# First full version: depthwise convolution, two batch norms, prototype gating and expert mixing as three hand-synchronised phases on five engines

A Trainium2 kernel in raw Bass, reviewed for correctness before it was run.

## The reference

~~~python
import numpy as np
import jax
import jax.numpy as jnp
def _softmax(x, axis=-1):
    return jax.nn.softmax(x, axis=axis)
def _gelu(x):
    return jax.nn.gelu(x, approximate=True)
def _silu(x):
    return jax.nn.silu(x)
def _sigmoid(x):
    return jax.nn.sigmoid(x)
def _layernorm(x, axis=-1, eps=1e-5):
    m = jnp.mean(x, axis=axis, keepdims=True)
    v = jnp.var(x, axis=axis, keepdims=True)
    return (x - m) / jnp.sqrt(v + eps)
def _scatter_add(tgt, idx, src, axis=0):
    return tgt.at[idx].add(src)
def _segment_sum(src, seg, n):
    return jax.ops.segment_sum(src, seg, n)
kernel_name = 'mk_conv_seq_d1_conv_nchw256_fca91c'
def setup_inputs(seed: int = 0):
    np.random.seed(seed)
    _w = jnp.asarray
    def _rec_inputs():
        import jax
        import jax.numpy as jnp
        _gk = jax.random.key(seed)
        x = -0.0002091 + 1 * jax.random.normal(jax.random.fold_in(_gk, 1), (32, 256, 56, 56), jnp.float32)
        return x
    x = _rec_inputs()
    def _L0_conv_setup():
        import jax, jax.numpy as jnp
        import numpy as np
        N, C, H, W = (32, 256, 56, 56)
        COUT = 256
        E = 4
        D = 64
        EPS = 1e-05
        def _batchnorm(x, scale, bias):
            m = jnp.mean(x, axis=(0, 2, 3), keepdims=True)
            v = jnp.var(x, axis=(0, 2, 3), keepdims=True)
            xn = (x - m) * jax.lax.rsqrt(v + EPS)
            return xn * scale[None, :, None, None] + bias[None, :, None, None]
        key = jax.random.key(seed)
        ks = jax.random.split(key, 8)
        x = jax.random.normal(ks[0], (N, C, H, W), dtype=jnp.float32)
        dw_w = jax.random.normal(ks[1], (C, 1, 3, 3), dtype=jnp.float32) * 0.1
        bn1_scale = jnp.ones((C,), jnp.float32)
        bn1_bias = jnp.zeros((C,), jnp.float32)
        proj_w = jax.random.normal(ks[2], (D, C), dtype=jnp.float32) * 0.05
        proj_b = jnp.zeros((D,), jnp.float32)
        prototypes = jax.random.normal(ks[3], (E, D), dtype=jnp.float32) * 0.02
        gamma = jnp.array(1.0, jnp.float32)
        expert_w = jax.random.normal(ks[4], (E, COUT, C), dtype=jnp.float32) * 0.05
        bn2_scale = jnp.ones((COUT,), jnp.float32)
        bn2_bias = jnp.zeros((COUT,), jnp.float32)
        return {'x': x, 'dw_w': dw_w, 'bn1_scale': bn1_scale, 'bn1_bias': bn1_bias, 'proj_w': proj_w, 'proj_b': proj_b, 'prototypes': prototypes, 'gamma': gamma, 'expert_w': expert_w, 'bn2_scale': bn2_scale, 'bn2_bias': bn2_bias}
    _L0_conv_all = _L0_conv_setup()
    _L0_conv_in = {k: v for k, v in _L0_conv_all.items() if k in ('dw_w', 'bn1_scale', 'bn1_bias', 'proj_w', 'proj_b', 'prototypes', 'gamma', 'expert_w', 'bn2_scale', 'bn2_bias', )}
    del _L0_conv_all
    return {
        "x": x,
        "L0_conv_dw_w": _L0_conv_in["dw_w"],
        "L0_conv_bn1_scale": _L0_conv_in["bn1_scale"],
        "L0_conv_bn1_bias": _L0_conv_in["bn1_bias"],
        "L0_conv_proj_w": _L0_conv_in["proj_w"],
        "L0_conv_proj_b": _L0_conv_in["proj_b"],
        "L0_conv_prototypes": _L0_conv_in["prototypes"],
        "L0_conv_gamma": _L0_conv_in["gamma"],
        "L0_conv_expert_w": _L0_conv_in["expert_w"],
        "L0_conv_bn2_scale": _L0_conv_in["bn2_scale"],
        "L0_conv_bn2_bias": _L0_conv_in["bn2_bias"],
    }
def reference(x, L0_conv_dw_w, L0_conv_bn1_scale, L0_conv_bn1_bias, L0_conv_proj_w, L0_conv_proj_b, L0_conv_prototypes, L0_conv_gamma, L0_conv_expert_w, L0_conv_bn2_scale, L0_conv_bn2_bias):
    import jax
    import jax.numpy as jnp
    def _L0_conv_ref(x, dw_w, bn1_scale, bn1_bias, proj_w, proj_b, prototypes, gamma, expert_w, bn2_scale, bn2_bias):
        import jax, jax.numpy as jnp
        import numpy as np
        N, C, H, W = (32, 256, 56, 56)
        COUT = 256
        E = 4
        D = 64
        EPS = 1e-05
        def _batchnorm(x, scale, bias):
            m = jnp.mean(x, axis=(0, 2, 3), keepdims=True)
            v = jnp.var(x, axis=(0, 2, 3), keepdims=True)
            xn = (x - m) * jax.lax.rsqrt(v + EPS)
            return xn * scale[None, :, None, None] + bias[None, :, None, None]
        residual = x
        y = jax.lax.conv_general_dilated(x, dw_w, window_strides=(1, 1), padding=((1, 1), (1, 1)), feature_group_count=C, dimension_numbers=('NCHW', 'OIHW', 'NCHW'))
        y = jax.nn.relu(_batchnorm(y, bn1_scale, bn1_bias))
        q = jnp.einsum('nchw,dc->ndhw', y, proj_w) + proj_b[None, :, None, None]
        q_norm2 = jnp.sum(q * q, axis=1)
        p_norm2 = jnp.sum(prototypes * prototypes, axis=1)
        qp = jnp.einsum('ndhw,ed->nehw', q, prototypes)
        dist2 = q_norm2[:, None] + p_norm2[None, :, None, None] - 2.0 * qp
        weights = jax.nn.softmax(-jnp.abs(gamma) * dist2, axis=1)
        expert_out = jnp.einsum('nchw,eoc->neohw', y, expert_w)
        mixed = jnp.einsum('neohw,nehw->nohw', expert_out, weights)
        out = jax.nn.relu(_batchnorm(mixed, bn2_scale, bn2_bias) + residual)
        return out
    def _gn(v, G=32, eps=1e-5):
        B_, C_, H_, W_ = v.shape
        g = v.reshape(B_, G, C_ // G, H_, W_)
        m = jnp.mean(g, axis=(2, 3, 4), keepdims=True)
        s = jnp.var(g, axis=(2, 3, 4), keepdims=True)
        return ((g - m) / jnp.sqrt(s + eps)).reshape(v.shape)
    def _ln_c(v, eps=1e-6):
        m = jnp.mean(v, axis=1, keepdims=True)
        s = jnp.var(v, axis=1, keepdims=True)
        return (v - m) / jnp.sqrt(s + eps)
    def _ln_t(v, eps=1e-5):
        m = jnp.mean(v, axis=-1, keepdims=True)
        s = jnp.var(v, axis=-1, keepdims=True)
        return (v - m) / jnp.sqrt(s + eps)
    def _to_tokens(v):
        B_, C_, H_, W_ = v.shape
        return v.reshape(B_, C_, H_ * W_).transpose(0, 2, 1)
    def _from_tokens(t, like):
        B_, C_, H_, W_ = like.shape
        return t.transpose(0, 2, 1).reshape(B_, C_, H_, W_)
    x = _L0_conv_ref(x, L0_conv_dw_w, L0_conv_bn1_scale, L0_conv_bn1_bias, L0_conv_proj_w, L0_conv_proj_b, L0_conv_prototypes, L0_conv_gamma, L0_conv_expert_w, L0_conv_bn2_scale, L0_conv_bn2_bias)
    return x
_drawn_inputs = setup_inputs
def setup_inputs(seed=0):
    import zlib
    import numpy as np
    out = dict(_drawn_inputs(seed))
    spreads = {'L0_conv_bn1_scale': (1.0, 0.2),
     'L0_conv_bn1_bias': (0.0, 0.1),
     'L0_conv_proj_b': (0.0, 0.676),
     'L0_conv_bn2_scale': (1.0, 0.2),
     'L0_conv_bn2_bias': (0.0, 0.1)}
    factors = {}
    for name, (base, spread) in spreads.items():
        noise = np.random.default_rng([zlib.crc32(name.encode()), seed]).standard_normal(out[name].shape)
        drawn = base * np.exp(spread * noise) if base else spread * noise
        out[name] = jnp.asarray(drawn.astype(out[name].dtype))
    for name, factor in factors.items():
        out[name] = (out[name] * factor).astype(out[name].dtype)
    return out
~~~

## The kernel

A first version; none has passed the check yet.

The kernel computes the whole block in three streaming phases with explicit semaphores. Phase one splits the nine depthwise taps between TensorE diagonal matmuls and VectorE multiply-adds, stores the result to DRAM and gathers batch statistics. Phase two normalises 512-pixel chunks, forms gates from prototype distances, mixes four experts with split-precision f32r matmuls, transposes back and measures again. Phase three applies the second normalisation, the residual and the ReLU.

~~~python
from contextlib import ExitStack
import concourse.bass as bass
from concourse import mybir
fp32 = mybir.dt.float32
f32r = mybir.dt.float32r
ALU = mybir.AluOpType
ACT = mybir.ActivationFunctionType
AX = mybir.AxisListType
N, C, H, W = 32, 256, 56, 56
E, D, COUT = 4, 64, 256
EPS = 1e-5
P = 128
G = C // P
HW = H * W
PIX = N * HW
UNITS = N * G
RING = 4
ROWS = 8
PARTS = H // ROWS
PE_TAPS = [(0, 0), (-1, 0), (1, 0), (0, -1)]
DVE_TAPS = [(dy, dx) for dy in (-1, 0, 1) for dx in (-1, 0, 1) if (dy, dx) not in PE_TAPS]
TILES = 4
CH = TILES * P
CHUNKS = PIX // CH
SLOTS = 4
BANK = 512
def tap(dy, dx):
    return 3 * (dy + 1) + dx + 1
def span(d, n):
    return max(0, -d), min(n, n - d)
def wait(engine, sem, value):
    if isinstance(value, int) and value <= 0:
        return
    engine.wait_ge(sem, value)
def exists(unit):
    return not isinstance(unit, int) or unit >= 0
def build(nc, x, dw, bn1s, bn1b, projT, projb, proto, protoT, gamma, expT, bn2s, bn2b, out):
    conv = nc.dram_tensor("conv_scratch", (G, P, PIX), fp32, kind="Internal").ap()
    mixd = nc.dram_tensor("mixed_scratch", (G, P, PIX), fp32, kind="Internal").ap()
    x_units = x.rearrange("n (g p) h w -> (n g) p (h w)", g=G)
    out_units = out.rearrange("n (g p) h w -> (n g) p (h w)", g=G)
    conv_units = conv.rearrange("g p (n q) -> n g p q", n=N)
    mix_units = mixd.rearrange("g p (n q) -> n g p q", n=N)
    conv_chunks = conv.rearrange("g p (c q) -> c p g q", q=CH)
    mix_chunks = mixd.rearrange("g p (c q) -> c p g q", q=CH)
    ctx = ExitStack()
    with ctx:
        def sb(name, shape, dt=fp32):
            return ctx.enter_context(nc.sbuf_tensor(name, shape, dt))
        def sem(name):
            return ctx.enter_context(nc.semaphore(name))
        xb = sb("x_ring", [P, RING, HW])
        yb = sb("conv_ring", [P, RING, HW])
        ring = xb[:, :, :].rearrange("p r q -> p (r q)")
        cv = ring[:, 0:SLOTS * G * CH].rearrange("p (s g q) -> p s g q", s=SLOTS, g=G)
        mo = ring[:, SLOTS * G * CH:2 * SLOTS * G * CH].rearrange("p (s g q) -> p s g q", s=SLOTS, g=G)
        y32 = sb("y_full", [P, 2, G, CH])
        yh = sb("y_high", [P, SLOTS, G, CH], f32r)
        yl = sb("y_low", [P, SLOTS, G, CH], f32r)
        wload = yb[:, 0, 0:G * E * COUT].rearrange("p (k n) -> p k n", k=G)
        pload = yb[:, 1, 0:G * 2 * D].rearrange("p (k n) -> p k n", k=G)
        wh = sb("experts_high", [P, G, E * COUT], f32r)
        wl = sb("experts_low", [P, G, E * COUT], f32r)
        ph = sb("proj_high", [P, G, 2 * D], f32r)
        pl = sb("proj_low", [P, G, 2 * D], f32r)
        qq = sb("q_and_square", [P, 2, CH])
        to_dist = sb("to_dist", [P, 32])
        logit_rows = sb("logit_rows", [P, 2, P])
        logit_t = sb("logit_pixels", [P, TILES, 32])
        top = sb("top_logit", [P, TILES])
        centered = sb("centered", [P, 2, TILES, E])
        ex = sb("exps", [P, 2, TILES, E])
        total = sb("exp_sum", [P, TILES])
        inv_total = sb("exp_sum_inverse", [P, TILES])
        gate = sb("gates", [P, 2, TILES, E])
        mix = sb("mix_ring", [P, TILES, COUT])
        ident = sb("identity", [P, P])
        diag = sb("tap_diagonals", [P, G, len(PE_TAPS), P])
        taps = sb("taps", [P, G, 9])
        st1 = sb("stats1_now", [P, RING, PARTS, 6])
        st1_all = sb("stats1", [P, UNITS // RING, RING, PARTS * 6])
        st2 = sb("stats2_now", [P, SLOTS, G, 6])
        st2_all = sb("stats2", [P, CHUNKS // SLOTS, SLOTS, G, 6])
        bnp = sb("bn_params", [P, 4, G])
        mv = sb("mean_var", [P, G, 2])
        var_eps, root_of = sb("var_eps", [P, G]), sb("root_of_var", [P, G])
        inverse, newton = sb("inverse_root", [P, G]), sb("newton", [P, G])
        aff = sb("bn_affine", [P, 2, 2, G])
        qb = sb("proj_bias", [P, 1])
        gam = sb("gamma_signs", [P, 3])
        pro = sb("prototypes", [P, D])
        prosq = sb("prototypes_sq", [P, D])
        pn2 = sb("prototype_norms", [P, 2])
        banks = [ctx.enter_context(nc.psum_tensor(f"bank{i}", [P, BANK], fp32)) for i in range(8)]
        expert_ps = [(banks[0], banks[1]), (banks[2], banks[3])]
        q_ps = banks[4]
        tr_ps = [banks[5], banks[6]]
        params = sem("params_loaded")
        ident_cleared, ident_ready = sem("ident_cleared"), sem("ident_ready")
        cleared, norms_ready, weights_ready = sem("cleared"), sem("norms_ready"), sem("weights_ready")
        x_in = [sem(f"x_loaded{i}") for i in range(RING)]
        part_done, part_copied = sem("conv_part_done"), sem("conv_part_copied")
        conv_ready, conv_measured = sem("conv_ready"), sem("conv_measured")
        conv_out = [sem(f"conv_stored{i}") for i in range(RING)]
        var_ready, root_ready, norm_ready = sem("var_ready"), sem("root_ready"), sem("norm_ready")
        conv_in = [sem(f"conv_loaded{i}") for i in range(SLOTS)]
        y_full, y_high, y_low = sem("y_full"), sem("y_high"), sem("y_low")
        q_done, qq_ready = sem("q_done"), sem("qq_ready")
        dist_done, logits_ready = sem("dist_done"), sem("logits_ready")
        centered_ready, exp_ready, gates_ready = sem("centered_ready"), sem("exp_ready"), sem("gates_ready")
        experts_done, mix_begun, mixed = sem("experts_done"), sem("mix_begun"), sem("mixed")
        transposed, evacuated, mix_measured = sem("transposed"), sem("evacuated"), sem("mix_measured")
        mix_out = [sem(f"mix_stored{i}") for i in range(SLOTS)]
        x_again = [sem(f"x_reloaded{i}") for i in range(RING)]
        mix_in = [sem(f"mix_reloaded{i}") for i in range(RING)]
        summed, out_ready = sem("residual_added"), sem("out_ready")
        out_stored = [sem(f"out_stored{i}") for i in range(RING)]
        block = ctx.enter_context(nc.Block())
        ITS1, ITS2 = UNITS // RING, CHUNKS // SLOTS
        N_PARAM_DMAS = 16
        def staged(engine, its, body):
            body(0, False)
            body(1, False)
            with engine.Fori(2, its - 1) as it:
                body(it, False)
            body(its - 1, True)
        @block.sync
        def _(sp):
            with nc.allow_non_contiguous_dma(reason="small parameters, once"):
                sp.dma_start(taps[:, :, :], dw.rearrange("(g p) t -> p g t", g=G)).then_inc(params, 16)
                sp.dma_start(gam[:, 0:1], gamma.partition_broadcast(P)).then_inc(params, 16)
                for i, v in enumerate((bn1s, bn1b, bn2s, bn2b)):
                    sp.dma_start(bnp[:, i, :], v.rearrange("(g p) -> p g", g=G)).then_inc(params, 16)
                for h in range(2):
                    sp.dma_start(qb[D * h:D * h + D, :], projb.rearrange("(p a) -> p a", a=1)).then_inc(params, 16)
                    sp.dma_start(pload[:, :, D * h:D * h + D],
                                 projT.rearrange("(k p) d -> p k d", k=G)).then_inc(params, 16)
                sp.dma_start(wload, expT.rearrange("(k p) n -> p k n", k=G)).then_inc(params, 16)
                sp.wait_ge(cleared, 1)
                sp.dma_start(to_dist[0:D, 0:E], protoT).then_inc(params, 16)
                for j in range(4):
                    sp.dma_start(pro[32 * j:32 * j + E, :], proto).then_inc(params, 16)
            def load_unit(n, g, slot):
                sp.dma_start(xb[:, slot, :], x_units[n * G + g]).then_inc(x_in[slot], 16)
            for k in range(RING - 1):
                load_unit(k // G, k % G, k)
            def body1(it, last):
                for k in range(RING):
                    u = RING * it + k
                    ahead = k + RING - 1
                    if not (last and ahead >= RING):
                        wait(sp, conv_ready, u)
                        load_unit(2 * it + ahead // G, ahead % G, ahead % RING)
                    sp.wait_ge(conv_ready, u + 1)
                    sp.dma_start(conv_units[2 * it + k // G, k % G], yb[:, k, :]).then_inc(conv_out[k], 16)
            staged(sp, ITS1, body1)
            for k in range(RING):
                sp.wait_ge(conv_out[k], 16 * ITS1)
            def load_chunk(c, slot):
                sp.dma_start(cv[:, slot], conv_chunks[c]).then_inc(conv_in[slot], 16)
            for c in range(SLOTS - 1):
                load_chunk(c, c)
            def body2(it, last):
                for j in range(SLOTS):
                    c = SLOTS * it + j
                    if not (last and j + SLOTS - 1 >= SLOTS):
                        wait(sp, y_full, c)
                        load_chunk(c + SLOTS - 1, (j + SLOTS - 1) % SLOTS)
                    sp.wait_ge(evacuated, c + 1)
                    sp.dma_start(mix_chunks[c], mo[:, j]).then_inc(mix_out[j], 16)
            staged(sp, ITS2, body2)
            for j in range(SLOTS):
                sp.wait_ge(mix_out[j], 16 * ITS2)
            sp.wait_ge(mix_measured, CHUNKS)
            def load_pair(n, g, slot):
                sp.dma_start(xb[:, slot, :], x_units[n * G + g]).then_inc(x_again[slot], 16)
                sp.dma_start(yb[:, slot, :], mix_units[n, g]).then_inc(mix_in[slot], 16)
            for k in range(RING - 1):
                load_pair(k // G, k % G, k)
            def body3(it, last):
                for k in range(RING):
                    u = RING * it + k
                    ahead = k + RING - 1
                    slot = ahead % RING
                    if not (last and ahead >= RING):
                        wait(sp, out_stored[slot], 16 * (it + ahead // RING))
                        load_pair(2 * it + ahead // G, ahead % G, slot)
                    sp.wait_ge(out_ready, u + 1)
                    sp.dma_start(out_units[u], yb[:, k, :]).then_inc(out_stored[k], 16)
            staged(sp, ITS1, body3)
            for k in range(RING):
                sp.wait_ge(out_stored[k], 16 * ITS1)
        @block.gpsimd
        def _(pool):
            nc.gpsimd.memset(ident[:, :], 0.0).then_inc(ident_cleared, 1)
            pool.wait_ge(ident_cleared, 1)
            nc.gpsimd.affine_select(out=ident[:, :], in_=ident[:, :], compare_op=ALU.not_equal, fill=1.0, base=0,
                                    pattern=[[-1, P]], channel_multiplier=1).then_inc(ident_ready, 1)
            def body2(it, last):
                for j in range(SLOTS):
                    c = SLOTS * it + j
                    pool.wait_ge(y_high, c + 1)
                    nc.gpsimd.tensor_tensor(yl[:, j], y32[:, j % 2], yh[:, j].bitcast(fp32),
                                            ALU.subtract).then_inc(y_low, 1)
            staged(pool, ITS2, body2)
        @block.scalar
        def _(act):
            act.wait_ge(params, 16 * N_PARAM_DMAS)
            nc.scalar.activation(prosq[:, :], pro[:, :], ACT.Square, accum_out=pn2[:, 0:1]).then_inc(norms_ready, 1)
            def body1(it, last):
                for k in range(RING):
                    u = RING * it + k
                    wait(act, conv_out[k], 16 * it)
                    wait(act, conv_measured, u - RING + 1)
                    for r in range(PARTS):
                        act.wait_ge(part_done, PARTS * u + r + 1)
                        nc.scalar.activation(yb[:, k, r * ROWS * W:(r + 1) * ROWS * W], banks[r][:, 0:ROWS * W],
                                             ACT.Copy).then_inc(part_copied, 1)
            act.wait_ge(weights_ready, 1)
            staged(act, ITS1, body1)
            def root(n):
                act.wait_ge(var_ready, n + 1)
                nc.scalar.activation(root_of[:, :], var_eps[:, :], ACT.Sqrt).then_inc(root_ready, 1)
            root(0)
            act.wait_ge(norm_ready, 1)
            def relu(c, it, j):
                act.wait_ge(conv_in[j % SLOTS], 16 * (it + 1 + j // SLOTS))
                wait(act, y_low, c - 1)
                for g in range(G):
                    done = nc.scalar.activation(y32[:, j % 2, g], cv[:, j % SLOTS, g], ACT.Relu,
                                                scale=aff[:, 0, 0, g:g + 1], bias=aff[:, 0, 1, g:g + 1])
                done.then_inc(y_full, 1)
            def square(c, j):
                act.wait_ge(q_done, c + 1)
                wait(act, dist_done, c - 1)
                nc.scalar.activation(qq[0:D, j % 2], q_ps[0:D, :], ACT.Identity, bias=qb[0:D, :])
                nc.scalar.activation(qq[D:P, j % 2], q_ps[D:P, :], ACT.Square, bias=qb[D:P, :]).then_inc(qq_ready, 1)
            def logits(c, j):
                act.wait_ge(dist_done, c + 1)
                wait(act, centered_ready, c - 1)
                nc.scalar.activation(logit_rows[:, j % 2], q_ps[:, 0:P], ACT.Identity,
                                     scale=gam[:, 2:3], bias=pn2[:, 1:2]).then_inc(logits_ready, 1)
            def exps(c, j):
                act.wait_ge(centered_ready, c + 1)
                wait(act, gates_ready, c - 1)
                nc.scalar.activation(ex[:, j % 2], centered[:, j % 2], ACT.Exp).then_inc(exp_ready, 1)
            def begin_mix(c, j, t):
                if t == 0:
                    act.wait_ge(gates_ready, c + 1)
                act.wait_ge(experts_done, TILES * c + t + 1)
                wait(act, transposed, TILES * (c - 1) + t + 1)
                nc.scalar.activation(mix[:, t], expert_ps[t % 2][0][:, 0:COUT], ACT.Copy,
                                     scale=gate[:, j % 2, t, 0:1]).then_inc(mix_begun, 1)
            def evacuate(c, it, j):
                act.wait_ge(transposed, TILES * (c + 1))
                wait(act, mix_out[j], 16 * it)
                wait(act, mix_measured, c - SLOTS + 1)
                for g in range(G):
                    done = nc.scalar.activation(mo[:, j, g], tr_ps[g][:, :], ACT.Copy)
                done.then_inc(evacuated, 1)
            relu(0, 0, 0)
            relu(1, 0, 1)
            square(0, 0)
            logits(0, 0)
            exps(0, 0)
            def body2(it, last):
                for j in range(SLOTS):
                    c = SLOTS * it + j
                    begin_mix(c, j, 0)
                    if exists(c - 1):
                        evacuate(c - 1, it if j else it - 1, (j - 1) % SLOTS)
                    if not (last and j + 2 >= SLOTS):
                        relu(c + 2, it, j + 2)
                    more = not (last and j + 1 >= SLOTS)
                    if more:
                        square(c + 1, j + 1)
                    begin_mix(c, j, 1)
                    if more:
                        logits(c + 1, j + 1)
                    begin_mix(c, j, 2)
                    if more:
                        exps(c + 1, j + 1)
                    begin_mix(c, j, 3)
            staged(act, ITS2, body2)
            evacuate(CHUNKS - 1, ITS2 - 1, SLOTS - 1)
            root(1)
            def body3(it, last):
                for k in range(RING):
                    act.wait_ge(summed, RING * it + k + 1)
                    nc.scalar.activation(yb[:, k, :], yb[:, k, :], ACT.Relu,
                                         bias=aff[:, 1, 1, k % G:k % G + 1]).then_inc(out_ready, 1)
            staged(act, ITS1, body3)
        @block.tensor
        def _(pe):
            pe.wait_ge(weights_ready, 1)
            def body1(it, last):
                for k in range(RING):
                    u = RING * it + k
                    pe.wait_ge(x_in[k], 16 * (it + 1))
                    image = xb[:, k, :].rearrange("p (h w) -> p h w", w=W)
                    for r in range(PARTS):
                        wait(pe, part_copied, PARTS * (u - 1) + r + 1)
                        sums = banks[r][:, 0:ROWS * W].rearrange("p (h w) -> p h w", w=W)
                        for i, (dy, dx) in enumerate(PE_TAPS):
                            (h0, h1), (w0, w1) = span(dy, H), span(dx, W)
                            h0, h1 = max(h0, r * ROWS), min(h1, (r + 1) * ROWS)
                            done = nc.tensor.matmul(sums[:, h0 - r * ROWS:h1 - r * ROWS, w0:w1],
                                                    diag[:, k % G, i, :],
                                                    image[:, h0 + dy:h1 + dy, w0 + dx:w1 + dx],
                                                    start=i == 0, stop=i == len(PE_TAPS) - 1)
                        done.then_inc(part_done, 1)
            staged(pe, ITS1, body1)
            def project(c, j):
                pe.wait_ge(y_low, c + 1)
                wait(pe, logits_ready, c)
                passes = [(w, y, k) for k in range(G) for w, y in ((ph, yh), (pl, yh), (ph, yl))]
                for i, (w, y, k) in enumerate(passes):
                    done = nc.tensor.matmul(q_ps[:, :], w[:, k, :], y[:, j % SLOTS, k, :],
                                            start=i == 0, stop=i == len(passes) - 1)
                done.then_inc(q_done, 1)
            def distances(c, j):
                pe.wait_ge(qq_ready, c + 1)
                pixels = qq[:, j % 2, :].rearrange("p (t b q) -> p b t q", t=TILES, q=32)
                for b in range(4):
                    done = nc.tensor.matmul(q_ps[32 * b:32 * b + 32, 0:P], to_dist[:, :], pixels[:, b],
                                            start=True, stop=True)
                done.then_inc(dist_done, 1)
            def experts(c, j, t):
                wait(pe, mixed, TILES * c + t - 1)
                for k in range(G):
                    for y, weights in ((yh, (wh, wl)), (yl, (wh,))):
                        for w in weights:
                            for half in range(2):
                                done = nc.tensor.matmul(
                                    expert_ps[t % 2][half][:, :], y[:, j, k, t * P:(t + 1) * P],
                                    w[:, k, half * BANK:(half + 1) * BANK],
                                    start=k == 0 and y is yh and w is wh, stop=k == G - 1 and y is yl)
                done.then_inc(experts_done, 1)
            def transpose(c, t):
                pe.wait_ge(mixed, TILES * c + t + 1)
                if t == 0:
                    wait(pe, evacuated, c)
                for g in range(G):
                    done = nc.tensor.transpose(tr_ps[g][:, t * P:(t + 1) * P], mix[:, t, g * P:(g + 1) * P],
                                               ident[:, :])
                done.then_inc(transposed, 1)
            pe.wait_ge(norm_ready, 1)
            project(0, 0)
            distances(0, 0)
            def body2(it, last):
                for j in range(SLOTS):
                    c = SLOTS * it + j
                    more = not (last and j + 1 >= SLOTS)
                    experts(c, j, 0)
                    if exists(c - 1):
                        transpose(c - 1, 3)
                    if more:
                        project(c + 1, j + 1)
                    experts(c, j, 1)
                    transpose(c, 0)
                    if more:
                        distances(c + 1, j + 1)
                    experts(c, j, 2)
                    transpose(c, 1)
                    experts(c, j, 3)
                    transpose(c, 2)
            staged(pe, ITS2, body2)
            transpose(CHUNKS - 1, 3)
        @block.vector
        def _(dve):
            nc.vector.memset(pro[:, :], 0.0)
            nc.vector.memset(to_dist[:, :], 0.0)
            nc.vector.memset(to_dist[D:P, 0:E], 1.0).then_inc(cleared, 1)
            dve.wait_ge(params, 16 * N_PARAM_DMAS)
            dve.wait_ge(ident_ready, 1)
            for whole, high, low in ((wload, wh, wl), (pload, ph, pl)):
                nc.vector.tensor_copy(high[:, :, :], whole)
                nc.vector.tensor_tensor(low[:, :, :], whole, high[:, :, :].bitcast(fp32), ALU.subtract)
            nc.vector.tensor_scalar(to_dist[0:D, 0:E], to_dist[0:D, 0:E], -2.0, None, ALU.mult)
            nc.vector.tensor_scalar(gam[:, 1:2], gam[:, 0:1], -1.0, None, ALU.mult)
            nc.vector.tensor_tensor(gam[:, 2:3], gam[:, 0:1], gam[:, 1:2], ALU.min)
            dve.wait_ge(norms_ready, 1)
            nc.vector.tensor_tensor(pn2[:, 1:2], pn2[:, 0:1], gam[:, 2:3], ALU.mult)
            for g in range(G):
                for i, (dy, dx) in enumerate(PE_TAPS):
                    done = nc.vector.tensor_scalar(diag[:, g, i, :], ident[:, :],
                                                   taps[:, g, tap(dy, dx):tap(dy, dx) + 1], None, ALU.mult)
            done.then_inc(weights_ready, 1)
            def body1(it, last):
                for k in range(RING):
                    u = RING * it + k
                    dve.wait_ge(part_copied, PARTS * (u + 1))
                    image = xb[:, k, :].rearrange("p (h w) -> p h w", w=W)
                    sums = yb[:, k, :].rearrange("p (h w) -> p h w", w=W)
                    for dy, dx in DVE_TAPS:
                        (h0, h1), (w0, w1) = span(dy, H), span(dx, W)
                        onto = sums[:, h0:h1, w0:w1]
                        done = nc.vector.scalar_tensor_tensor(
                            out=onto, in0=image[:, h0 + dy:h1 + dy, w0 + dx:w1 + dx],
                            scalar=taps[:, k % G, tap(dy, dx):tap(dy, dx) + 1], in1=onto,
                            op0=ALU.mult, op1=ALU.add)
                    done.then_inc(conv_ready, 1)
                    for r in range(PARTS):
                        done = nc.vector.bn_stats(st1[:, k, r, :], yb[:, k, r * ROWS * W:(r + 1) * ROWS * W])
                    done.then_inc(conv_measured, 1)
                nc.vector.tensor_copy(st1_all[:, it].rearrange("p k s -> p (k s)"),
                                      st1[:, :, :, :].rearrange("p k r s -> p (k r s)"))
            staged(dve, ITS1, body1)
            def normalise(n, stats):
                for g in range(G):
                    nc.vector.bn_aggr(mv[:, g, :], stats(g))
                nc.vector.tensor_scalar(var_eps[:, :], mv[:, :, 1], EPS, None, ALU.add).then_inc(var_ready, 1)
                dve.wait_ge(root_ready, n + 1)
                nc.vector.reciprocal(inverse[:, :], root_of[:, :])
                nc.vector.tensor_tensor(newton[:, :], inverse[:, :], inverse[:, :], ALU.mult)
                nc.vector.tensor_tensor(newton[:, :], newton[:, :], var_eps[:, :], ALU.mult)
                nc.vector.tensor_scalar(newton[:, :], newton[:, :], -0.5, 1.5, ALU.mult, ALU.add)
                nc.vector.tensor_tensor(inverse[:, :], inverse[:, :], newton[:, :], ALU.mult)
                nc.vector.tensor_tensor(aff[:, n, 0], inverse[:, :], bnp[:, 2 * n], ALU.mult)
                nc.vector.tensor_tensor(newton[:, :], mv[:, :, 0], aff[:, n, 0], ALU.mult)
                nc.vector.tensor_tensor(aff[:, n, 1], bnp[:, 2 * n + 1], newton[:, :],
                                        ALU.subtract).then_inc(norm_ready, 1)
            normalise(0, lambda g: st1_all[:, :, :, :].rearrange("p i (n g) s -> p (i n) g s", g=G)[:, :, g])
            def round_y(c, j):
                dve.wait_ge(y_full, c + 1)
                wait(dve, experts_done, TILES * (c - SLOTS + 1))
                nc.vector.tensor_copy(yh[:, j % SLOTS], y32[:, j % 2]).then_inc(y_high, 1)
            def center(c, j):
                dve.wait_ge(logits_ready, c + 1)
                nc.vector.transpose(logit_t[:, :, :].rearrange("p t e -> p (t e)"), logit_rows[:, j % 2])
                nc.vector.tensor_reduce(out=top[:, :], in_=logit_t[:, :, 0:E], axis=AX.X, op=ALU.max)
                nc.vector.tensor_tensor(centered[:, j % 2], logit_t[:, :, 0:E],
                                        top[:, :].unsqueeze(2).broadcast_to([P, TILES, E]),
                                        ALU.subtract).then_inc(centered_ready, 1)
            def gates(c, j):
                dve.wait_ge(exp_ready, c + 1)
                nc.vector.tensor_reduce(out=total[:, :], in_=ex[:, j % 2], axis=AX.X, op=ALU.add)
                nc.vector.reciprocal(inv_total[:, :], total[:, :])
                nc.vector.tensor_tensor(gate[:, j % 2], ex[:, j % 2],
                                        inv_total[:, :].unsqueeze(2).broadcast_to([P, TILES, E]),
                                        ALU.mult).then_inc(gates_ready, 1)
            def mix_tile(c, j, t):
                dve.wait_ge(mix_begun, TILES * c + t + 1)
                for e in range(1, E):
                    done = nc.vector.scalar_tensor_tensor(
                        out=mix[:, t], in0=expert_ps[t % 2][e // 2][:, (e % 2) * COUT:(e % 2 + 1) * COUT],
                        scalar=gate[:, j % 2, t, e:e + 1], in1=mix[:, t], op0=ALU.mult, op1=ALU.add)
                done.then_inc(mixed, 1)
            def measure(c, j):
                dve.wait_ge(evacuated, c + 1)
                for g in range(G):
                    done = nc.vector.bn_stats(st2[:, j, g, :], mo[:, j, g])
                done.then_inc(mix_measured, 1)
            def keep_stats(it):
                nc.vector.tensor_copy(st2_all[:, it].rearrange("p j g s -> p (j g s)"),
                                      st2[:, :, :, :].rearrange("p j g s -> p (j g s)"))
            round_y(0, 0)
            round_y(1, 1)
            center(0, 0)
            gates(0, 0)
            def body2(it, last):
                for j in range(SLOTS):
                    c = SLOTS * it + j
                    more = not (last and j + 1 >= SLOTS)
                    mix_tile(c, j, 0)
                    if not (last and j + 2 >= SLOTS):
                        round_y(c + 2, j + 2)
                    mix_tile(c, j, 1)
                    if exists(c - 1):
                        measure(c - 1, (j - 1) % SLOTS)
                        if j == 0:
                            keep_stats(it - 1)
                    if more:
                        center(c + 1, j + 1)
                    mix_tile(c, j, 2)
                    if more:
                        gates(c + 1, j + 1)
                    mix_tile(c, j, 3)
            staged(dve, ITS2, body2)
            measure(CHUNKS - 1, SLOTS - 1)
            keep_stats(ITS2 - 1)
            normalise(1, lambda g: st2_all[:, :, :, :].rearrange("p i j g s -> p (i j) g s")[:, :, g])
            def body3(it, last):
                for k in range(RING):
                    dve.wait_ge(x_again[k], 16 * (it + 1))
                    dve.wait_ge(mix_in[k], 16 * (it + 1))
                    nc.vector.scalar_tensor_tensor(out=yb[:, k, :], in0=yb[:, k, :],
                                                   scalar=aff[:, 1, 0, k % G:k % G + 1], in1=xb[:, k, :],
                                                   op0=ALU.mult, op1=ALU.add).then_inc(summed, 1)
            staged(dve, ITS1, body3)
def kernel(**inputs):
    import numpy as np
    import concourse.bacc as bacc
    from concourse.bass_utils import run_bass_kernel_spmd
    arr = {k.replace("L0_conv_", ""): np.asarray(v) for k, v in inputs.items()}
    laid = {
        "x": arr["x"],
        "dw": arr["dw_w"].reshape(C, 9),
        "bn1s": arr["bn1_scale"], "bn1b": arr["bn1_bias"],
        "projT": arr["proj_w"].T, "projb": arr["proj_b"],
        "proto": arr["prototypes"], "protoT": arr["prototypes"].T,
        "gamma": arr["gamma"].reshape(1),
        "expT": arr["expert_w"].transpose(2, 0, 1).reshape(C, E * COUT),
        "bn2s": arr["bn2_scale"], "bn2b": arr["bn2_bias"],
    }
    laid = {k: np.ascontiguousarray(v) for k, v in laid.items()}
    nc = bacc.Bacc("TRN2", target_bir_lowering=False, num_devices=1)
    args = [nc.dram_tensor(f"in_{k}", v.shape, mybir.dt.from_np(v.dtype), kind="ExternalInput").ap() for k, v in laid.items()]
    out = nc.dram_tensor("out", (N, COUT, H, W), fp32, kind="ExternalOutput").ap()
    build(nc, *args, out)
    result = run_bass_kernel_spmd(nc, [{f"in_{k}": v for k, v in laid.items()}], core_ids=[0])
    return result.results[0]["out"]
~~~

## The check

The check is the build for the chip, then a run in the instruction-level simulator with its race detector on. The run must end, and the outputs must be finite and agree with the reference within bounds. The ways it can end:

A. it passes
B. a data race: two accesses to the same memory (SBUF, PSUM or DRAM) that nothing orders, a PSUM bank conflict among them
C. a semaphore race: a wait that different increments can meet, or an increment or clear that is not ordered with a wait and can change what the wait sees
D. deadlock or hang: instructions wait on each other for ever, whether the build finds the cycle, the simulator stops, or the run times out
E. NaN or inf turns up in an output or on the way
F. wrong values: finite, but they differ from the reference by more than the check allows
G. a read of memory that was never written or still holds another tile's data, or an access out of bounds
H. the build refuses the kernel: no space, an operand or instruction that the hardware rules do not allow, or a check of the builder such as low-precision accumulation
I. the chip stops the program with an error

## The review, before the run

**Phase 1 rings.** SP reloads the `xb` slot of unit u-1 after `wait(sp, conv_ready, u)`. TensorE's reads of that unit come earlier still, through `part_done` and `part_copied`. ScalarE refills `yb[:, k]` after `conv_out[k] >= 16*it` and `conv_measured >= u-3`, which cover the store and the statistics of unit u-4. Bank r is rewritten after `part_copied >= 7*(u-1)+r+1`. The weights staged in `yb` slots 0 and 1 are consumed before `weights_ready`, which ScalarE awaits first.

**Setup.** The `params` DMAs number 1+1+4+4+1+1+4 = 16, equal to `N_PARAM_DMAS`, and only the total is awaited. The `pro` and `to_dist` DMAs follow `cleared`.

**Phase 2 buffers.**
- `cv`: reload of chunk c+3 waits for `y_full >= c`, so chunk c-1 has been read.
- `y32`: `relu(c)` waits for `y_low >= c-1`, behind both readers of chunk c-2.
- `yh`/`yl`: `round_y` waits for `experts_done >= 4*(c-3)`. Pool inherits that order through `y_high`.
- `q_ps`: `project` waits for `logits_ready >= c`, and `distances` waits for `qq_ready`.
- `expert_ps`: two bank pairs. `experts` waits for `mixed >= 4c+t-1`. VectorE reads only after `mix_begun`, so it never shares a bank with ScalarE.
- `mix`, `tr_ps`, `mo`: ordered by `transposed`, by `evacuated`, and by `mix_out` with `mix_measured`.
- `gate`, `ex`, `centered`, `logit_rows`: two deep, and each overwrite follows the reader of chunk c-2.

**Progress.** Chunks 0 and 1 trace through without a cycle. ScalarE's `relu(c+2)` needs a load that SP issued in step c-1, before SP waits for `evacuated >= c`. VectorE's `measure(c-1)` needs `transpose(c-1,3)`, which TensorE issues right after `experts(c,0)`. The peeled trips 0, 1 and last give every loop the same trips: 16, 49 and 16. Waits at or below zero are skipped only in the integer trips.

**Phase changes.** SP drains every `conv_out` to 256 before the chunk loads. It drains every `mix_out` to 784 and `mix_measured` to 196 before reusing `xb` and `yb`. Phase-three slots wait for `out_stored[slot]` at the right count.

**Semaphores.** Each compute semaphore has one incrementing engine. Each ring DMA semaphore has one transfer in flight.

**Layout.** `pixels[:, b]` puts pixel 128t+32b+q at quadrant b, column 32t+q. The 32x32 block transpose then yields partition 32b+q, tile t. Unused `to_dist` columns are zero, so every row read is defined. The centre tap comes first with `start` and covers all 448 columns. Edge spans match padding 1.

**Space.** SBUF comes to about 196.4 KB per partition before padding. The Trainium skill's SBUF page gives about 208 KiB usable. PSUM uses seven of eight banks.

**Numerics.** The high/low split drops only the low-by-low product. One Newton step repairs the table square root. Statistics cover 224 × 448 = 196 × 512 = 100352 pixels.

**Least trust.** Long VectorE chains, such as `mix_tile` and `normalise`, read their own previous output with no semaphore. The skill's Vector engine page says draining the pipe does not make that safe on silicon. Whether a race detector objects depends on whether it treats one engine's program order as ordering. Pool, the engine whose cores run apart, does get its wait through `ident_cleared`. VectorE is a single in-order queue, so acceptance is more likely than not.

The second doubt is builder strictness. `distances` pairs a flat `[32, 128]` output with a `[128, 4, 32]` moving operand. It also writes to partition 96, which the skill's TensorE page allows. `bn_aggr` receives `[P, 32, 42]` rather than groups of 6. Element counts agree in both cases: 128, and 1344 = 224 × 6.

No ordering or index fault remains after the trace. The residual risk lies in the two doubts above.

A 57%, B 14%, C 2%, D 4%, E 1%, F 6%, G 2%, H 13%, I 1%.

Forecast: A.

## The result

The version failed with a data race.

~~~text
RaceCondition: Single-core race (core 0)
WRITE(to_dist) without proper synchronization with prior op WRITE(to_dist) which is DVE instruction #2, but this WRITE is only synchronized with DVE instructions through #0.
Prior Instruction I-3492 : DVE Memset out=[dt.float32@to_dist_set:[[32, 128], [1, 32]]] mode=Const constant=0 
Current Instruction I-3493 : DVE Memset out=[dt.float32@to_dist_set+2048:[[32, 64], [1, 4]]] mode=Const constant=1065353216  update:S[cleared]++1
~~~

## The repair

A later version passed the same check. Against the failing version:

~~~diff
--- before.py
+++ after.py
@@ -99,6 +99,10 @@
         ident_cleared, ident_ready = sem("ident_cleared"), sem("ident_ready")
         cleared, norms_ready, weights_ready = sem("cleared"), sem("norms_ready"), sem("weights_ready")
         x_in = [sem(f"x_loaded{i}") for i in range(RING)]
+        setup, norm_step = sem("setup_steps"), sem("norm_steps")
+        tap_added, stats1_kept, stats2_kept = sem("tap_added"), sem("stats1_kept"), sem("stats2_kept")
+        turned, top_ready = sem("logits_turned"), sem("top_ready")
+        total_ready, inverse_ready, expert_added = sem("total_ready"), sem("inverse_ready"), sem("expert_added")
         part_done, part_copied = sem("conv_part_done"), sem("conv_part_copied")
         conv_ready, conv_measured = sem("conv_ready"), sem("conv_measured")
         conv_out = [sem(f"conv_stored{i}") for i in range(RING)]
@@ -368,17 +372,22 @@
             transpose(CHUNKS - 1, 3)
         @block.vector
         def _(dve):
+            steps = [0]
+            def then(instruction):
+                instruction.then_inc(setup, 1)
+                steps[0] += 1
+                dve.wait_ge(setup, steps[0])
             nc.vector.memset(pro[:, :], 0.0)
-            nc.vector.memset(to_dist[:, :], 0.0)
+            then(nc.vector.memset(to_dist[:, :], 0.0))
             nc.vector.memset(to_dist[D:P, 0:E], 1.0).then_inc(cleared, 1)
             dve.wait_ge(params, 16 * N_PARAM_DMAS)
             dve.wait_ge(ident_ready, 1)
             for whole, high, low in ((wload, wh, wl), (pload, ph, pl)):
-                nc.vector.tensor_copy(high[:, :, :], whole)
+                then(nc.vector.tensor_copy(high[:, :, :], whole))
                 nc.vector.tensor_tensor(low[:, :, :], whole, high[:, :, :].bitcast(fp32), ALU.subtract)
             nc.vector.tensor_scalar(to_dist[0:D, 0:E], to_dist[0:D, 0:E], -2.0, None, ALU.mult)
-            nc.vector.tensor_scalar(gam[:, 1:2], gam[:, 0:1], -1.0, None, ALU.mult)
-            nc.vector.tensor_tensor(gam[:, 2:3], gam[:, 0:1], gam[:, 1:2], ALU.min)
+            then(nc.vector.tensor_scalar(gam[:, 1:2], gam[:, 0:1], -1.0, None, ALU.mult))
+            then(nc.vector.tensor_tensor(gam[:, 2:3], gam[:, 0:1], gam[:, 1:2], ALU.min))
             dve.wait_ge(norms_ready, 1)
             nc.vector.tensor_tensor(pn2[:, 1:2], pn2[:, 0:1], gam[:, 2:3], ALU.mult)
             for g in range(G):
@@ -392,68 +401,96 @@
                     dve.wait_ge(part_copied, PARTS * (u + 1))
                     image = xb[:, k, :].rearrange("p (h w) -> p h w", w=W)
                     sums = yb[:, k, :].rearrange("p (h w) -> p h w", w=W)
-                    for dy, dx in DVE_TAPS:
+                    for i, (dy, dx) in enumerate(DVE_TAPS):
+                        if i:
+                            dve.wait_ge(tap_added, (len(DVE_TAPS) - 1) * u + i)
                         (h0, h1), (w0, w1) = span(dy, H), span(dx, W)
                         onto = sums[:, h0:h1, w0:w1]
                         done = nc.vector.scalar_tensor_tensor(
                             out=onto, in0=image[:, h0 + dy:h1 + dy, w0 + dx:w1 + dx],
                             scalar=taps[:, k % G, tap(dy, dx):tap(dy, dx) + 1], in1=onto,
                             op0=ALU.mult, op1=ALU.add)
-                    done.then_inc(conv_ready, 1)
+                        done.then_inc(tap_added if i < len(DVE_TAPS) - 1 else conv_ready, 1)
+                    dve.wait_ge(conv_ready, u + 1)
+                    if k == 0:
+                        wait(dve, stats1_kept, it)
                     for r in range(PARTS):
                         done = nc.vector.bn_stats(st1[:, k, r, :], yb[:, k, r * ROWS * W:(r + 1) * ROWS * W])
                     done.then_inc(conv_measured, 1)
+                dve.wait_ge(conv_measured, RING * (it + 1))
                 nc.vector.tensor_copy(st1_all[:, it].rearrange("p k s -> p (k s)"),
-                                      st1[:, :, :, :].rearrange("p k r s -> p (k r s)"))
+                                      st1[:, :, :, :].rearrange("p k r s -> p (k r s)")).then_inc(stats1_kept, 1)
             staged(dve, ITS1, body1)
-            def normalise(n, stats):
+            norm_steps = [0]
+            def step(instruction):
+                instruction.then_inc(norm_step, 1)
+                norm_steps[0] += 1
+                dve.wait_ge(norm_step, norm_steps[0])
+            def normalise(n, stats, kept):
+                dve.wait_ge(kept, ITS1 if n == 0 else ITS2)
                 for g in range(G):
-                    nc.vector.bn_aggr(mv[:, g, :], stats(g))
+                    step(nc.vector.bn_aggr(mv[:, g, :], stats(g)))
                 nc.vector.tensor_scalar(var_eps[:, :], mv[:, :, 1], EPS, None, ALU.add).then_inc(var_ready, 1)
                 dve.wait_ge(root_ready, n + 1)
-                nc.vector.reciprocal(inverse[:, :], root_of[:, :])
-                nc.vector.tensor_tensor(newton[:, :], inverse[:, :], inverse[:, :], ALU.mult)
-                nc.vector.tensor_tensor(newton[:, :], newton[:, :], var_eps[:, :], ALU.mult)
-                nc.vector.tensor_scalar(newton[:, :], newton[:, :], -0.5, 1.5, ALU.mult, ALU.add)
-                nc.vector.tensor_tensor(inverse[:, :], inverse[:, :], newton[:, :], ALU.mult)
-                nc.vector.tensor_tensor(aff[:, n, 0], inverse[:, :], bnp[:, 2 * n], ALU.mult)
-                nc.vector.tensor_tensor(newton[:, :], mv[:, :, 0], aff[:, n, 0], ALU.mult)
+                step(nc.vector.reciprocal(inverse[:, :], root_of[:, :]))
+                step(nc.vector.tensor_tensor(newton[:, :], inverse[:, :], inverse[:, :], ALU.mult))
+                step(nc.vector.tensor_tensor(newton[:, :], newton[:, :], var_eps[:, :], ALU.mult))
+                step(nc.vector.tensor_scalar(newton[:, :], newton[:, :], -0.5, 1.5, ALU.mult, ALU.add))
+                step(nc.vector.tensor_tensor(inverse[:, :], inverse[:, :], newton[:, :], ALU.mult))
+                step(nc.vector.tensor_tensor(aff[:, n, 0], inverse[:, :], bnp[:, 2 * n], ALU.mult))
+                step(nc.vector.tensor_tensor(newton[:, :], mv[:, :, 0], aff[:, n, 0], ALU.mult))
                 nc.vector.tensor_tensor(aff[:, n, 1], bnp[:, 2 * n + 1], newton[:, :],
                                         ALU.subtract).then_inc(norm_ready, 1)
-            normalise(0, lambda g: st1_all[:, :, :, :].rearrange("p i (n g) s -> p (i n) g s", g=G)[:, :, g])
+            normalise(0, lambda g: st1_all[:, :, :, :].rearrange("p i (n g) s -> p (i n) g s", g=G)[:, :, g],
+                      stats1_kept)
             def round_y(c, j):
                 dve.wait_ge(y_full, c + 1)
                 wait(dve, experts_done, TILES * (c - SLOTS + 1))
                 nc.vector.tensor_copy(yh[:, j % SLOTS], y32[:, j % 2]).then_inc(y_high, 1)
             def center(c, j):
                 dve.wait_ge(logits_ready, c + 1)
-                nc.vector.transpose(logit_t[:, :, :].rearrange("p t e -> p (t e)"), logit_rows[:, j % 2])
-                nc.vector.tensor_reduce(out=top[:, :], in_=logit_t[:, :, 0:E], axis=AX.X, op=ALU.max)
+                wait(dve, centered_ready, c)
+                nc.vector.transpose(logit_t[:, :, :].rearrange("p t e -> p (t e)"),
+                                    logit_rows[:, j % 2]).then_inc(turned, 1)
+                dve.wait_ge(turned, c + 1)
+                nc.vector.tensor_reduce(out=top[:, :], in_=logit_t[:, :, 0:E], axis=AX.X,
+                                        op=ALU.max).then_inc(top_ready, 1)
+                dve.wait_ge(top_ready, c + 1)
                 nc.vector.tensor_tensor(centered[:, j % 2], logit_t[:, :, 0:E],
                                         top[:, :].unsqueeze(2).broadcast_to([P, TILES, E]),
                                         ALU.subtract).then_inc(centered_ready, 1)
             def gates(c, j):
                 dve.wait_ge(exp_ready, c + 1)
-                nc.vector.tensor_reduce(out=total[:, :], in_=ex[:, j % 2], axis=AX.X, op=ALU.add)
-                nc.vector.reciprocal(inv_total[:, :], total[:, :])
+                wait(dve, gates_ready, c)
+                nc.vector.tensor_reduce(out=total[:, :], in_=ex[:, j % 2], axis=AX.X,
+                                        op=ALU.add).then_inc(total_ready, 1)
+                dve.wait_ge(total_ready, c + 1)
+                nc.vector.reciprocal(inv_total[:, :], total[:, :]).then_inc(inverse_ready, 1)
+                dve.wait_ge(inverse_ready, c + 1)
+                wait(dve, mixed, TILES * (c - 1))
                 nc.vector.tensor_tensor(gate[:, j % 2], ex[:, j % 2],
                                         inv_total[:, :].unsqueeze(2).broadcast_to([P, TILES, E]),
                                         ALU.mult).then_inc(gates_ready, 1)
             def mix_tile(c, j, t):
                 dve.wait_ge(mix_begun, TILES * c + t + 1)
                 for e in range(1, E):
+                    if e > 1:
+                        dve.wait_ge(expert_added, (E - 2) * (TILES * c + t) + e - 1)
                     done = nc.vector.scalar_tensor_tensor(
                         out=mix[:, t], in0=expert_ps[t % 2][e // 2][:, (e % 2) * COUT:(e % 2 + 1) * COUT],
                         scalar=gate[:, j % 2, t, e:e + 1], in1=mix[:, t], op0=ALU.mult, op1=ALU.add)
-                done.then_inc(mixed, 1)
-            def measure(c, j):
+                    done.then_inc(expert_added if e < E - 1 else mixed, 1)
+            def measure(c, it, j):
                 dve.wait_ge(evacuated, c + 1)
+                if j == 0:
+                    wait(dve, stats2_kept, it)
                 for g in range(G):
                     done = nc.vector.bn_stats(st2[:, j, g, :], mo[:, j, g])
                 done.then_inc(mix_measured, 1)
             def keep_stats(it):
+                dve.wait_ge(mix_measured, SLOTS * (it + 1))
                 nc.vector.tensor_copy(st2_all[:, it].rearrange("p j g s -> p (j g s)"),
-                                      st2[:, :, :, :].rearrange("p j g s -> p (j g s)"))
+                                      st2[:, :, :, :].rearrange("p j g s -> p (j g s)")).then_inc(stats2_kept, 1)
             round_y(0, 0)
             round_y(1, 1)
             center(0, 0)
@@ -467,7 +504,7 @@
                         round_y(c + 2, j + 2)
                     mix_tile(c, j, 1)
                     if exists(c - 1):
-                        measure(c - 1, (j - 1) % SLOTS)
+                        measure(c - 1, it if j else it - 1, (j - 1) % SLOTS)
                         if j == 0:
                             keep_stats(it - 1)
                     if more:
@@ -477,9 +514,10 @@
                         gates(c + 1, j + 1)
                     mix_tile(c, j, 3)
             staged(dve, ITS2, body2)
-            measure(CHUNKS - 1, SLOTS - 1)
+            measure(CHUNKS - 1, ITS2 - 1, SLOTS - 1)
             keep_stats(ITS2 - 1)
-            normalise(1, lambda g: st2_all[:, :, :, :].rearrange("p i j g s -> p (i j) g s")[:, :, g])
+            normalise(1, lambda g: st2_all[:, :, :, :].rearrange("p i j g s -> p (i j) g s")[:, :, g],
+                      stats2_kept)
             def body3(it, last):
                 for k in range(RING):
                     dve.wait_ge(x_again[k], 16 * (it + 1))
~~~

## Which parts matter

Each of these was run through the same check:

- only the part of the repair at lines 102 to 372 (from `part_done, part_copied = sem("conv_part_done"), sem("conv_part_copied"`) of the failing version: failed with a data race ("RaceCondition: Single-core race (core 0) / READ(experts_high) without proper synchronization with prior op WRITE(experts_high) which is DVE instruction #4, but this READ is only synchronized with DVE instructions through #3. / Prior Instruction I-3497 : DVE TensorCopy wait:S[ident_ready]>=1 out=[dt.float32r@experts_high_set:[[2048, 128], [1, 2048]]] in=[dt.float32@conv_ring_set:[[12544, 128], [1, 2048]]] ")
- the repair without its part at lines 377 to 395 (from `nc.vector.tensor_copy(high[:, :, :], whole)`) of the failing version: failed with a data race ("RaceCondition: Single-core race (core 0) / READ(experts_high) without proper synchronization with prior op WRITE(experts_high) which is DVE instruction #4, but this READ is only synchronized with DVE instructions through #3. / Prior Instruction I-3497 : DVE TensorCopy wait:S[ident_ready]>=1 out=[dt.float32r@experts_high_set:[[2048, 128], [1, 2048]]] in=[dt.float32@conv_ring_set:[[12544, 128], [1, 2048]]] ")
- the repair without its part at lines 430 to 438 (from `nc.vector.transpose(logit_t[:, :, :].rearrange("p t e -> p (t e)"), lo`) of the failing version: failed with a data race ("RaceCondition: Single-core race (core 0) / READ(logit_pixels) without proper synchronization with prior op WRITE(logit_pixels) which is DVE instruction #817, but this READ is only synchronized with DVE instructions through #815. / Prior Instruction I-3919 : DVE StreamTranspose wait:S[logits_ready]>=1 out=[dt.float32@logit_pixels_set:[[128, 128], [1, 128]]] in=[dt.float32@logit_rows_set:[[256, 128], [1, 128]]] ")

## Why

**The fault.** The kernel orders engines against each other but does not order VectorE against itself. Dependent VectorE instructions stand one after another with no semaphore between them. The check does not accept VectorE's issue order as ordering.

The first pair to trip it is in the setup:

`nc.vector.memset(to_dist[:, :], 0.0)`
`nc.vector.memset(to_dist[D:P, 0:E], 1.0).then_inc(cleared, 1)`

`memset(pro)` is DVE instruction #1, the full clear of `to_dist` is #2, and the memset of ones is #3. The message shows the ones going to offset 2048, which is 64 rows of 32. They cover 64 partitions and 4 columns, all inside the region that #2 clears, and constant 1065353216 is 1.0f. Instruction #2 increments nothing and VectorE has waited on nothing, so #3 is "only synchronized with DVE instructions through #0". Two overlapping writes have no order.

**The same omission recurs.** Running only the part at lines 102 to 372 adds the semaphores and `then(nc.vector.memset(to_dist[:, :], 0.0))`. The first message disappears and the next one names `experts_high`, written by DVE #4, the first `tensor_copy(high...)`. The read is covered through #3 for a countable reason. Instruction #3 increments `cleared`, SP issues its last five parameter DMAs after that, and VectorE waits for all 16 on `params`. Nothing covers #4 before the subtract reads `high`. The repair without lines 377 to 395 fails with the same text.

The repair without lines 430 to 438 fails on `logit_pixels`, with the transpose as DVE #817. The number can be counted:
- setup has 19 instructions;
- sixteen phase-one trips have 4 × (5 + 7) + 1 = 49 each, 784 in all;
- `normalise(0)` has 11;
- two `round_y` calls bring the total to 816.

So #817 is the transpose of `center(0, 0)`. Its wait on `logits_ready` leads back through `y_high` to `round_y(0, 0)`, which is #815. The `tensor_reduce` that reads `logit_t` has no wait covering #817.

**The repair.** It gives producers that lacked one a completion increment and puts a VectorE wait before the consumer. These are `then` in setup, `tap_added`, `step` in `normalise`, `turned`, `top_ready`, `total_ready`, `inverse_ready`, `expert_added`, and `stats1_kept` and `stats2_kept` on the copies that `normalise` reads. VectorE now also waits on its own existing `conv_ready`, `conv_measured` and `mix_measured`. It also orders reuse: `stats1_kept` and `stats2_kept` for `st1` and `st2`, `centered_ready >= c` for `logit_t`, `gates_ready >= c` for `inv_total`, and `mixed >= 4*(c-1)` for `gate`. These are real waits on completion, so they cure the missing order rather than silence the check.

Only `then` on the `to_dist` clear concerns the printed message. The new `it` argument supplies a wait value, and `kept` the semaphore that `normalise` waits on before it reads the kept statistics. No hunk addresses a different fault, and no engine other than VectorE changes.

**Not settled.** Each run stops at its first race. No run left out alone the waits in `normalise`, in `mix_tile` or around the statistics, or any single reuse wait. The waits on `tap_added` were left out only together with setup waits, which fail earlier.

## On a chip

Probably yes for the class: the Vector engine page that the review cites reports stale data, measured on trn2 in two cases where one VectorE instruction reads what the one before it wrote with no semaphore between, and chains such as `mix_tile` and `center` have a dependence of that form, though neither is one of the measured cases. The pair in the message is write after write, which those measurements do not cover, and by that page's model of held instructions the second memset, whose output starts in another quadrant, would start only after the first had finished, so the pair's own harm on a chip is not shown.

## The review in hindsight

The review named the cause and then chose another letter. Under "Least trust" it wrote that long VectorE chains "read their own previous output with no semaphore", and it noted that draining the pipe does not make that safe.

The step that went wrong is "VectorE is a single in-order queue, so acceptance is more likely than not." It assumed, unchecked, that a race detector would count issue order as ordering, although the fact it had just cited says issue order is not enough. B was left at 14%. The closing claim, "No ordering or index fault remains after the trace", was too strong beside the doubt raised a few lines earlier.

The trace of buffers mainly followed edges between engines. It never asked, for each VectorE instruction, which wait covers the previous writer on VectorE. The setup shows the answer at once: two consecutive memsets overlap on partitions 64 to 127, columns 0 to 3, and the first carries no `then_inc`. The code also held a model of the missing step in `pool.wait_ge(ident_cleared, 1)`, a wait by an engine on its own memset. The review explained that away as peculiar to Pool.

## What to carry to other kernels

In a kernel synchronised by hand, check dependencies inside VectorE as strictly as those between engines: for each VectorE instruction, name the wait or explicit drain that covers the last writer of every region it reads or overwrites, and the wait or explicit drain that covers the last readers of every region it overwrites. Start with setup code, where a small memset over part of a larger one is already a dependent pair. When a race is reported, look for the whole class, because the check stops at the first pair: here curing one pair only moved the message to the next.
